# A change to a kernel

A Trainium2 kernel in raw Bass. Each change is traced through the code before it is run; then its result is given, and at the end why.

## The inputs

The reference program's inputs, by name, type and shape:

~~~text
x: float32 [16, 128, 512]
ctx_2048: float32 [16, 128, 512]
itok_B_779_1933: int32 [16]
L0_ffn_gate_w: float32 [8, 512]
L0_ffn_w1: float32 [8, 1024, 512]
L0_ffn_w2: float32 [8, 512, 1024]
L0_ffn_w3: float32 [8, 1024, 512]
~~~

## The kernel

This version passes the check below. Parts that the changes do not touch are left out, as marked.

~~~python
from contextlib import ExitStack
import numpy as np
import concourse.bass as bass
from concourse import mybir
ALU = mybir.AluOpType
ACT = mybir.ActivationFunctionType
F32 = mybir.dt.float32
BF16 = mybir.dt.bfloat16
I32 = mybir.dt.int32
U32 = mybir.dt.uint32
AX_X = mybir.AxisListType.X
P = 128
LOOP_FIRST, LOOP_LAST = 2, 6
LEAD = 4
ENGINE_STEPS = {"prep": 10, "keys": 4, "z": 4, "route_a": 6, "route_b": 5}
class Batch:
    def __init__(self, pair, parity, low, high):
        self.pair, self.parity = pair, parity
        self.low, self.high = low, high
    @property
    def n(self):
        return self.pair * 2 + self.parity
    def plus(self, k):
        p = self.parity + k
        return Batch(self.pair + p // 2, p % 2, self.low + k, self.high + k)
    def within(self, first, last):
        inside = first <= self.low and self.high <= last
        assert inside or self.high < first or self.low > last
        return inside
class Steps:
    def __init__(self, wait, sem, index, each):
        self.wait, self.sem, self.index, self.each, self.done = wait, sem, index, each, 0
    def step(self, instruction):
        self.done += 1
        instruction.then_inc(self.sem, 1)
        self.wait(self.sem, self.index * self.each + self.done)
    def end(self):
        assert self.done == self.each, (self.done, self.each)
def build(nc, x, ctx_kv, lengths, wpack, gate_t, out):
    B, HD, L = x.shape
    LK = ctx_kv.shape[2]
    H = 8
    DH = HD // H
    E, _, WLEN = wpack.shape
    D = L
    I = WLEN // (3 * D // P)
    KD, KI = D // P, I // P
    assert WLEN == KD * I * 2 + KI * D and HD == P and L == LK == 512
    SCALE = 1.0 / (64 ** 0.5 * float(np.log(20)))
    EPS = 1e-5
    TOK = B * P
    REG = TOK + P
    T = (2 * TOK + E * (P - 1)) // P
    SURE = 2 * TOK // P
    CH = 1024
    NCH = WLEN // CH
    CH2 = 2 * CH
    NCH2 = WLEN // CH2
    NCH_UP = 2 * KD * I // CH2
    KROWS, MROW = 6 * DH, 6 * DH
    ROW = D + 2
    OWN = 6
    pd = nc.dram_tensor("parts_dram", [B, 2, P, 6, L], BF16, kind="Internal").ap()
    zs = nc.dram_tensor("slots_dram", [E * REG, ROW], F32, kind="Internal").ap()
    ys = nc.dram_tensor("expert_out_dram", [T * P, D], F32, kind="Internal").ap()
    sums_dram = nc.dram_tensor("sums_dram", [B, H, L], F32, kind="Internal").ap()
    recips_dram = nc.dram_tensor("recips_dram", [B, H, L], F32, kind="Internal").ap()
    maxima_dram = nc.dram_tensor("maxima_dram", [B, 2, H * L], BF16, kind="Internal").ap()
    with ExitStack() as cx:
        def sb(name, shape, dt):
            return cx.enter_context(nc.sbuf_tensor(name, shape, dt))
        def pb(name, shape, dt=F32):
            return cx.enter_context(nc.psum_tensor(name, shape, dt))
        def sem(name):
            return cx.enter_context(nc.semaphore(name))
        xres = sb("xres", [P, B, L], F32)
        W = sb("W", [P, 2 * 2 * WLEN], BF16)
        stage = sb("stage", [P, 2, CH], F32)
        ident = sb("ident", [P, P], F32)
        numbers = sb("numbers", [P, E], F32)
        first_rows = sb("first_rows", [P, E], F32)
        margin = sb("margin", [P, 2], F32)
        experts2 = sb("experts2", [P, B, 2], F32)
        rows = sb("rows", [P, B, 2], F32)
        half = 2 * WLEN
        probs = W[:, half:half + 16384].bitcast(F32).rearrange("p (b j k q) -> p b j k q", b=2, j=4, k=2)
        ks = W[:, half + 16384:half + 24576].rearrange("p (b h k) -> p b h k", b=2, h=H)
        U = sb("U", [P, 11264], F32)
# ... lines 89 to 115 left out
        zsc = sb("zsc", [P, 4], F32)
        gw = sb("gw", [P, KD, E], F32)
        sorted8 = sb("sorted8", [P, E], F32)
        order8 = sb("order8", [P, E], U32)
        masks = sb("masks", [P, 2, E], F32)
        place = sb("place", [P, 3, E], F32)
        maskb = sb("maskb", [P, E], BF16)
        mask_sum = sb("mask_sum", [P, E], BF16)
        ltri = sb("ltri", [P, P], BF16)
        onesb = sb("onesb", [P, P], BF16)
        idx = sb("idx", [P, 2, 2], I32)
        tio_i = sb("tio_i", [P, T + 1], I32)
        tio = sb("tio", [P, 2, T + 1], F32)
        tile_at = sb("tile_at", [P, B], F32)
# ... lines 130 to 133 left out
        last_b = sb("last_b", [P, B], BF16)
# ... lines 135 to 138 left out
        fidx = sb("fidx", [P, B, 2], I32)
        small = U[:, 8192:9216]
        t3 = U[:, 7168:7168 + T * (E - 1)].rearrange("p (t e) -> p t e", e=E - 1)
        c3 = U[:, 7680:7680 + 2 * B * E].rearrange("p (n e) -> p n e", e=E)
        k3 = U[:, 7936:7936 + E * B].rearrange("p (e k) -> p e k", k=B)
        tiles, cum, tbase, base, delta, zero_rows = (small[:, n * E:(n + 1) * E] for n in range(6))
        row_t = small[:, 192:192 + T]
        at_base = small[:, 256:256 + 2 * B]
        until = norm[:, 0:B * B].rearrange("p (b k) -> p b k", k=B)
# ... lines 148 to 163 left out
        misc = pb("misc", [P, 512])
        up = [[p1[0][:, 0:512], p1[1][:, 0:512]], [p1[0][:, 512:1024], p1[1][:, 512:1024]]]
        names = """setup numbered consts rows_set gate_in len_in ln_ready sb_ready table_chain
# ... lines 167 to 169 left out
            gate_ready gate_used mask_ready rank_ready rank_used idx_ready rec_ready st1_steps
            st2_steps st1_ready st2_ready prep_done z_ready mt_ready m_steps m_ready chunk_steps
            chunk2_steps w_ready w_up_ready tab_ready zero_out tiles_done x_hi x_lo up_ready silu_done h_ready
            h_hi h_lo yb_ready pool_held dve_held sp_held act_held comb_steps comb_done own_steps own_done own_out out_done last_ready last_counted needs_ready row_gate margin_ready row_steps gate_steps row_read rows_zero zero_act
            attn_done cnt_ready zero_ready tables_done cv_zero table_prep""".split()
        S = {n: sem(n) for n in names}
        loads = [sem(f"loads{i}") for i in range(2)]
# ... lines 177 to 183 left out
        y_out = [sem(f"y_out{i}") for i in range(2)]
        g_in = [sem(f"g_in{i}") for i in range(B)]
        def slots(engine, body):
            for b in range(-3, 2 * LOOP_FIRST):
                body(Batch(b // 2, b % 2, b, b))
            with engine.Fori(LOOP_FIRST, LOOP_LAST) as i:
                for par in range(2):
                    body(Batch(i, par, 2 * LOOP_FIRST + par, 2 * LOOP_LAST - 2 + par))
            for b in range(2 * LOOP_LAST, B + 2):
                body(Batch(b // 2, b % 2, b, b))
        def gathered(b):
            return in_w[:, b] if b < 12 else in_u[:, b - 12]
        N_CONST = 9
# ... lines 197 to 201 left out
            def reload(b, half_h):
                heads = slice(4 * half_h, 4 * half_h + 4)
                for n, stacked in enumerate((qs, ks)):
                    sp.dma_start(stacked[0:KROWS, b.parity, heads, :],
                                 pd[bass.ds(b.n, 1), n, 4 * DH * half_h:4 * DH * (half_h + 1)].rearrange(
                                     "o (h d) c q -> (o d c) h q", h=4)).then_inc(st_in[b.parity][half_h], 16)
            def store_parts(b, n):
                dst = pd[bass.ds(b.n, 1), n].rearrange("o p c q -> (o p) c q")
                src = parts[:, b.parity]
                for first, count, part in ((0, 3, 0), (3, 2, 1), (5, 1, 2)):
                    values = src[:, 0:count, :] if n == 0 else \
                        src[:, 3 + part:4 + part, :].to_broadcast([P, count, L])
                    sp.dma_start(dst[:, first:first + count, :], values).then_inc(S[("queries_out", "keys_out")[n]], 16)
# ... lines 215 to 281 left out
            def load_row(t, par, later=True):
                if later:
                    sp.wait_ge(S["row_read"], t - 1)
                    sp.nop().then_inc(S["sp_held"], 1)
                r = sp.value_load(tab[0:1, 0, bass.ds(t, 1)], min_val=0, max_val=E * REG - P)
                sp.dma_start(xrow[:, par, :], zs[bass.ds(r, P), :]).then_inc(xrow_in[par], 16)
            def turn_x(t, par, first=False):
                sp.wait_ge(S["x_lo"], t + 1)
                if not first:
                    sp.wait_ge(S["up_ready"], t * 2 - 2)
                sp.nop().then_inc(S["sp_held"], 1)
                sp.dma_start_transpose(xT[:, par].rearrange("p s k t -> p (s k) t"),
                                       xb[:, :, :].rearrange("p s d -> p (s d)")).then_inc(xt_in[par], 16)
            def turn_h(t, par, first=False):
                for n in range(2):
                    sp.wait_ge(S["h_lo"], t * 2 + n + 1)
                    if not first and n == 0:
                        sp.nop().then_inc(S["sp_held"], 1)
                        sp.wait_ge(S["tiles_done"], t)
                    sp.nop().then_inc(S["sp_held"], 1)
                    sp.dma_start_transpose(hT[:, par, n].rearrange("p s k t -> p (s k) t"),
                                           hb[:, n].rearrange("p s i -> p (s i)")).then_inc(ht_in[n], 16)
            def store_tile(t, par):
                sp.wait_ge(S["yb_ready"], t + 1)
                sp.dma_start(ys[bass.ds(t * P, P), :], yb[:, par, :]).then_inc(y_out[par], 16)
            def step(t, par, first=False, x=True, row=True):
                turn_h(t, par, first)
                if x:
                    turn_x(t + 2, par)
                if row:
                    load_row(t + 4, par)
                if not first:
                    store_tile(t - 1, 1 - par)
# ... lines 315 to 339 left out
        def _(pool):
            g = nc.gpsimd
            def hold(semaphore, value):
                pool.wait_ge(semaphore, value)
                g.nop().then_inc(S["pool_held"], 1)
# ... lines 345 to 368 left out
            def high_low(steps, dst_hi, dst_lo, src, tmp=None, moving=False):
                if moving:
                    steps.step(g.tensor_tensor(dst_hi, src, zero[:, :].to_broadcast(src.shape), ALU.add))
                else:
                    steps.step(g.tensor_scalar(dst_hi, src, 1.0, 0.0, ALU.mult, ALU.add))
                steps.step(g.tensor_tensor(tmp if tmp is not None else dst_lo, src, dst_hi, ALU.subtract))
            def split_chunk(n, n_pair, par):
                steps = Steps(hold, S["chunk_steps"], n, 2)
                hold(w_in[par], n_pair * 16 + 16)
                col = n * CH
                high_low(steps, W[:, bass.ds(col, CH)], W[:, bass.ds(col + WLEN, CH)], stage[:, par, :], moving=True)
                steps.end()
            def slot(b):
# ... lines 382 to 434 left out
                if pv2.within(0, B - 1):
                    hold(S["idx_ready"], b.n - 1)
                    g.tensor_copy(z[:, b.parity, D + 1:D + 2],
                                  experts2[:, bass.ds(pv2.n, 1), 0:1].rearrange("p o a -> p (o a)")) \
                        .then_inc(S["row_steps"], 1)
                    hold(S["row_steps"], b.n - 1)
                    hold(S["row_gate"], b.n - 1)
                    for a in range(2):
                        pool.indirect_dma_start(
                            out=zs[:, :], out_offset=bass.IndirectOffsetOnAxis(ap=idx[:, b.parity, a:a + 1], axis=0),
                            in_=z[:, b.parity, :], in_offset=None).then_inc(slots_out[b.parity], 16)
                if b.within(0, 0):
                    g.memset(z[:, 0, :], 0.0).then_inc(S["rows_zero"], 1)
                    hold(S["rows_zero"], 1)
                    pool.dma_start(zs[0:P, :], z[:, 0, :]).then_inc(S["zero_out"], 16)
                    for t in range(SURE, T):
                        pool.dma_start(ys[t * P:(t + 1) * P, :], z[:, 0, 0:D]).then_inc(S["zero_out"], 16)
# ... lines 452 to 473 left out
            def load(e, ch):
                pool.dma_start(stage2[:, ch % 2, :], wpack[bass.ds(e, 1), :, ch * CH2:(ch + 1) * CH2].rearrange(
                    "o p c -> p (o c)")).then_inc(w2_in[ch % 2], 16)
# ... lines 477 to 513 left out
            def gather(b):
                for par in range(2):
                    stored = pool.value_load(btab[0:1, par, b:b + 1], min_val=16, max_val=16 * ((T + 1) // 2))
                    hold(y_out[par], stored)
                for a in range(2):
                    pool.indirect_dma_start(
                        out=gathered(b)[:, a, :], out_offset=None, in_=ys[:, :],
                        in_offset=bass.IndirectOffsetOnAxis(ap=fidx[:, b, a:a + 1], axis=0)) \
                        .then_inc(g_in[b], 16)
            def combine(b):
                hold(g_in[b], 32)
                if b == 0:
                    hold(S["x1_kept"], B)
                g.tensor_tensor(xres[:, b, :], xres[:, b, :], gathered(b)[:, 0, :], ALU.add) \
                    .then_inc(S["own_steps"], 1)
                hold(S["own_steps"], b + 1)
                g.tensor_tensor(xres[:, b, :], xres[:, b, :], gathered(b)[:, 1, :], ALU.add) \
                    .then_inc(S["own_done"], 1)
            def put_out(b):
                hold(S["own_done"], b + 1)
                pool.dma_start(out[b:b + 1].rearrange("o p d -> p o d"), xres[:, b:b + 1, :]) \
                    .then_inc(S["own_out"], 16)
# ... lines 536 to 542 left out
        def _(act):
# ... lines 544 to 548 left out
            def slot(b):
                nb, pv, pv2 = b.plus(1), b.plus(-1), b.plus(-2)
                full, behind = b.within(0, B - 1), pv.within(0, B - 1)
                if b.within(-2, -2):
                    act.wait_ge(S["consts"], 2)
                    for rows_ in (W[96:128, half + 16384:half + 24576], U[96:128, 0:4096].bitcast(BF16)):
                        s.activation(rows_, zero[96:128, 0:1].to_broadcast([32, 8192]), ACT.Copy) \
                            .then_inc(S["rows_set"], 1)
                    act.wait_ge(S["rows_set"], 3)
                    s.activation(ks[MROW:MROW + 2], ks[MROW:MROW + 2], ACT.Copy, bias=1.0).then_inc(S["rows_set"], 1)
                def exps(w, us_):
                    if not full:
                        return
                    for u in us_:
                        j, kk = u // 2, u % 2
                        if u == 0 and (w >= 2 or b.within(1, B - 1)):
                            act.wait_ge(S["pv_done"], b.n * 4 + (w - 1))
                        act.wait_ge(S["scores_ready"], b.n * 32 + (8 * w + u + 1))
                        s.activation(probs[:, w % 2, j, kk, :], sc[u % 2][:, :], ACT.Exp) \
                            .then_inc(S["exp_done"], 1)
                def take_out(bb, gr):
                    act.wait_ge(S["pv_done"], bb.n * 4 + 2 * gr + 2)
                    if bb.within(1, B - 1):
                        act.wait_ge(S["u_ready"], bb.n)
                        act.wait_ge(S["sums_out"], bb.n * 32)
                    s.activation(og[:, gr, :], ob[:, :], ACT.Copy).then_inc(S["og_ready"], 1)
# ... lines 575 to 590 left out
                if pv.within(0, B - 1):
                    act.wait_ge(S["u_ready"], b.n)
                    if pv.within(1, B - 1):
                        act.wait_ge(S["z_ready"], b.n - 1)
                        s.nop().then_inc(S["act_held"], 1)
                        act.wait_ge(S["x1_kept"], b.n - 1)
                    s.activation(us[:, :], misc[:, :], ACT.Copy).then_inc(S["us_ready"], 1)
                exps(1, range(4, 8))
                if pv2.within(0, B - 1):
                    act.wait_ge(S["margin_ready"], b.n - 1)
                    s.activation(z[:, b.parity, D:D + 1], margin[:, b.parity:b.parity + 1], ACT.Exp) \
                        .then_inc(S["row_gate"], 1)
                exps(2, range(6))
                if full:
# ... lines 605 to 614 left out
            def x_high(t, par, first=False):
                act.wait_ge(xrow_in[par], (t - par) * 8 + 16)
                if not first:
                    act.wait_ge(xt_in[1 - par], (t - 1 - (1 - par)) * 8 + 16)
                s.activation(xb[:, 0, :], xrow[:, par, 0:D], ACT.Copy).then_inc(S["x_hi"], 1)
            def tile(t, par, first=False, x=True):
                if not first:
                    act.wait_ge(S["h_ready"], t * 2)
                for n in range(2):
                    act.wait_ge(S["up_ready"], t * 2 + n + 1)
                    s.activation(act_g[:, n * 512:(n + 1) * 512], up[n][0], ACT.Silu).then_inc(S["silu_done"], 1)
                if x:
                    x_high(t + 2, par)
# ... lines 628 to 641 left out
        def _(dve):
            v = nc.vector
            dve.wait_ge(S["ln_ready"], 2)
            v.tensor_scalar(sb_col[:, :], sb_col[:, :], SCALE, None, ALU.mult).then_inc(S["sb_ready"], 1)
            def number():
                dve.wait_ge(S["consts"], N_CONST)
                st = Steps(dve.wait_ge, S["table_chain"], 0, 7)
                dve.wait_ge(S["numbered"], 1)
                st.step(v.tensor_copy(tio[:, 0, :], tio_i[:, :]))
                st.step(v.tensor_copy(numbers[:, :], tio_i[:, 0:E]))
                st.step(v.tensor_scalar(first_rows[:, :], numbers[:, :], float(REG), None, ALU.mult))
                st.step(v.tensor_scalar(tio[:, 1, :], tio[:, 0, :], float(P), None, ALU.mult))
                st.step(v.tensor_copy(tile_at[:, :], tio[:, 1, 0:B]))
                st.step(v.memset(tile_at[:, 0:1], -1.0))
                st.step(v.tensor_tensor(upto[:, :, :], numbers[:, :].unsqueeze(2).to_broadcast([P, E, E]),
                                        numbers[:, :].unsqueeze(1).to_broadcast([P, E, E]), ALU.is_ge))
                st.end()
            def slot(b):
                nb, pv, pv2, ahead2 = b.plus(1), b.plus(-1), b.plus(-2), b.plus(2)
                def maxima(ks_):
                    for i in ks_:
                        k = (i + LEAD) % 16
                        bb = nb if i + LEAD < 16 else ahead2
                        if not bb.within(0, B - 1):
                            continue
                        if k == 0 and bb.within(2, B - 1):
                            dve.wait_ge(S["mt_ready"], bb.n - 1)
                        dve.wait_ge(S["p1_ready"], bb.n * 16 + (k + 1))
                        v.tensor_reduce(nm[:, bb.parity, 2 * k:2 * k + 2],
                                        p1[k % 2][:, :].rearrange("p (c k) -> p c k", c=2), AX_X, ALU.max,
                                        negate=True).then_inc(S["p1_used"], 1)
                routes = pv2.within(0, B - 1)
                maxima(range(0, 2))
                if routes:
                    a_steps = Steps(dve.wait_ge, S["route_a_steps"], pv2.n, ENGINE_STEPS["route_a"])
                    dve.wait_ge(S["gate_ready"], b.n - 1)
                    two = experts2[:, bass.ds(pv2.n, 1), :].rearrange("p o a -> p (o a)")
                    v.nop().then_inc(S["dve_held"], 1)
                    a_steps.step(v.max(sorted8[:, :], misc[:, 0:E]))
                    v.nop().then_inc(S["dve_held"], 1)
                    a_steps.step(v.max_index(order8[:, :], sorted8[:, :], misc[:, 0:E]))
                    v.nop().then_inc(S["gate_used"], 1)
                maxima(range(2, 3))
                if routes:
                    a_steps.step(v.tensor_tensor(margin[:, b.parity:b.parity + 1], sorted8[:, 1:2], sorted8[:, 0:1],
                                                 ALU.subtract))
                    v.nop().then_inc(S["margin_ready"], 1)
                    a_steps.step(v.tensor_copy(two, order8[:, 0:2]))
                    a_steps.step(v.tensor_tensor(masks[:, :, :], numbers[:, :].unsqueeze(1).to_broadcast([P, 2, E]),
                                                 two.unsqueeze(2).to_broadcast([P, 2, E]), ALU.is_equal))
                    a_steps.step(v.tensor_tensor(maskb[:, :], masks[:, 0, :], masks[:, 1, :], ALU.add))
                    a_steps.end()
                    v.nop().then_inc(S["mask_ready"], 1)
                maxima(range(3, 6))
                if pv.within(0, B - 1):
                    dve.wait_ge(S["den_in"], b.n * 16)
                    if pv.within(1, B - 1):
# ... lines 699 to 701 left out
                if lb.within(0, B - 1):
# ... lines 703 to 709 left out
                    dve.wait_ge(S["st1_steps"], b.n + 4)
                    v.nop().then_inc(S["dve_held"], 1)
                    v.bn_aggr(mv1[:, lb.parity, :], st1[:, :]).then_inc(S["st1_ready"], 1)
                maxima(range(6, 8))
                if routes:
                    b_steps = Steps(dve.wait_ge, S["route_b_steps"], pv2.n, ENGINE_STEPS["route_b"])
                    dve.wait_ge(S["rank_ready"], b.n - 1)
                    b_steps.step(v.tensor_tensor(place[:, 2, :], misc[:, 0:E], first_rows[:, :], ALU.add))
                    v.nop().then_inc(S["rank_used"], 1)
                    b_steps.step(v.tensor_tensor(mask_sum[:, :], mask_sum[:, :], maskb[:, :], ALU.add))
                    b_steps.step(v.tensor_tensor(place[:, 0:2, :], masks[:, :, :],
                                                 place[:, 2, :].unsqueeze(1).to_broadcast([P, 2, E]), ALU.mult))
                maxima(range(8, 9))
                if routes:
                    row = rows[:, bass.ds(pv2.n, 1), :].rearrange("p o a -> p (o a)")
                    b_steps.step(v.tensor_reduce(row, place[:, 0:2, :], AX_X, ALU.add))
                    if b.within(4, B + 1):
                        dve.wait_ge(slots_out[pv2.parity], pv2.pair * 32)
                    v.nop().then_inc(S["dve_held"], 1)
                    b_steps.step(v.tensor_copy(idx[:, b.parity, :], row))
                    b_steps.end()
                    v.nop().then_inc(S["idx_ready"], 1)
                maxima(range(9, 10))
                if b.within(-3, -3):
                    k_steps = Steps(dve.wait_ge, S["keys_steps"], 0, ENGINE_STEPS["keys"])
                    pt = parts[:, 0]
                    k_steps.step(v.tensor_copy(pt[:, 3, :], cin[:, 0, :]))
# ... lines 737 to 741 left out
                if b.within(-3, -3):
# ... lines 743 to 750 left out
                    q_steps.end()
                    v.nop().then_inc(S["prep_steps"], ENGINE_STEPS["prep"] - 4)
                    v.nop().then_inc(S["prep_done"], 1)
                if b.within(-2, -2):
                    v.memset(mask_sum[:, :], 0.0).then_inc(S["rows_set"], 1)
                    number()
                maxima(range(10, 12))
                if nb.within(0, B - 1):
                    dve.wait_ge(S["mt_ready"], b.n + 2)
                    if nb.within(1, B - 1):
                        dve.wait_ge(S["m_out"], b.n * 16 + 16)
                    v.tensor_copy(mrow[:, 0, :], misc[0:32, 0:P]).then_inc(S["m_steps"], 1)
                    dve.wait_ge(S["m_steps"], b.n + 2)
                    v.tensor_tensor(mrow[:, 1, :], misc[0:32, 0:P], mrow[:, 0, :], ALU.subtract) \
# ... lines 765 to 783 left out
            def take_y(t, par, early=False):
                dve.wait_ge(S["tiles_done"], t + 2)
                if not early:
                    dve.wait_ge(y_out[par], (t - par) * 8)
                v.tensor_scalar(yb[:, par, :], ob[:, :], gates[:, bass.ds(t, 1)], None, ALU.mult).then_inc(S["yb_ready"], 1)
            def x_low(t, par):
                dve.wait_ge(S["x_hi"], t + 1)
                v.tensor_tensor(xb[:, 1, :], xrow[:, par, 0:D], xb[:, 0, :], ALU.subtract).then_inc(S["x_lo"], 1)
            def row_gates(t, par):
# ... lines 793 to 796 left out
                v.tensor_scalar(total[:, :], other, 1.0, None, ALU.add).then_inc(S["row_read"], 1)
                dve.wait_ge(S["row_read"], t + 1)
                v.nop().then_inc(S["dve_held"], 1)
                v.reciprocal(total[:, :], total[:, :]).then_inc(S["gate_steps"], 1)
                dve.wait_ge(S["gate_steps"], t * 3 + 2)
                v.nop().then_inc(S["dve_held"], 1)
                v.tensor_scalar(own, own, total[:, 0:1], None, ALU.mult).then_inc(S["gate_steps"], 1)
                dve.wait_ge(S["gate_steps"], t * 3 + 3)
                v.nop().then_inc(S["dve_held"], 1)
            st = Steps(dve.wait_ge, S["table_chain"], 1, 7)
            link = st.step
            dve.wait_ge(S["pv_done"], 4 * B)
            chosen = experts2[:, :, :].rearrange("p b a -> p (b a)").unsqueeze(2)
            link(v.tensor_tensor(c3, numbers[:, :].unsqueeze(1).to_broadcast([P, 2 * B, E]),
                                 chosen.to_broadcast([P, 2 * B, E]), ALU.is_equal))
            link(v.tensor_tensor(last_b[:, :], c3[:, 0:2 * B:2, E - 1], c3[:, 1:2 * B:2, E - 1], ALU.add))
            v.nop().then_inc(S["last_ready"], 1)
            dve.wait_ge(S["cnt_ready"], 1)
            cnt = misc[:, 0:E]
            link(v.tensor_tensor(zero_rows, cnt, first_rows[:, :], ALU.add))
            link(v.tensor_copy(etab[:, 0, 1:E], zero_rows[:, 1:E]))
            link(v.tensor_scalar(etab[:, 0, 0:1], zero_rows[:, 0:1], float(P), None, ALU.max))
            v.nop().then_inc(S["zero_ready"], 1)
            link(v.tensor_tensor(k3, cnt.unsqueeze(2).to_broadcast([P, E, B]),
                                 tile_at[:, :].unsqueeze(1).to_broadcast([P, E, B]), ALU.is_gt))
            link(v.tensor_reduce(tiles, k3, AX_X, ALU.add))
            link(v.tensor_tensor(upto[:, :, :], upto[:, :, :], tiles.unsqueeze(1).to_broadcast([P, E, E]), ALU.mult))
# ... lines 824 to 840 left out
            link(v.scalar_tensor_tensor(base, tbase, -float(P), first_rows[:, :], ALU.mult, ALU.add))
            link(v.tensor_tensor(c3, c3, base.unsqueeze(1).to_broadcast([P, 2 * B, E]), ALU.mult))
            link(v.tensor_reduce(at_base, c3, AX_X, ALU.add))
            link(v.tensor_tensor(fidx[:, :, :], rows[:, :, :],
                                 at_base.rearrange("p (b a) -> p b a", a=2), ALU.subtract))
            x_low(0, 0)
            link(v.tensor_copy(before_last[:, :], cum[:, E - 2:E - 1]))
            v.nop().then_inc(S["tables_done"], 1)
            def tile(t, par, first=False, early=False, x=True):
                for n in range(2):
                    gated, silu = up[n][1], act_g[:, n * 512:(n + 1) * 512]
# ... lines 852 to 854 left out
                    v.tensor_tensor(hb[:, n, 0, :], gated, silu, ALU.mult).then_inc(S["h_hi"], 1)
# ... lines 856 to 862 left out
                    v.tensor_tensor(hb[:, n, 1, :], gated, hb[:, n, 0, :], ALU.subtract).then_inc(S["h_lo"], 1)
# ... lines 864 to 908 left out
        def _(pe):
# ... lines 910 to 912 left out
            def slot(b):
# ... lines 914 to 931 left out
                def score(w, u):
                    j, kk = u // 2, u % 2
                    h, kc = 4 * (w // 2) + j, 2 * (w % 2) + kk
                    if w == 0 and u == 0:
                        if b.within(0, 0):
                            pe.wait_ge(S["rows_set"], 4)
                        pe.wait_ge(S["m_in"], b.n * 16 + 16)
                    if w or u >= 2 or b.within(1, B - 1):
                        pe.wait_ge(S["exp_done"], b.n * 32 + (8 * w + u - 1))
                    m.matmul(sc[u % 2][:, :], ks[:, b.parity, h, kc * P:(kc + 1) * P], qs[:, b.parity, h, :],
                             start=True, stop=True).then_inc(S["scores_ready"], 1)
                def values(bb, w, kk):
                    pe.wait_ge(S["exp_done"], bb.n * 32 + (8 * w + 7 + kk))
# ... lines 945 to 958 left out
                for w in range(4):
                    for u in range(8):
# ... lines 961 to 1002 left out
                        if (w, u) == (1, 6) and pv2.within(0, B - 1):
                            pe.wait_ge(*reader)
                            pe.wait_ge(S["mask_ready"], b.n - 1)
                            m.matmul(misc[:, 0:E], ltri[:, :], maskb[:, :], start=True, stop=False)
                            m.matmul(misc[:, 0:E], onesb[:, :], mask_sum[:, :], start=False, stop=True) \
                                .then_inc(S["rank_ready"], 1)
                            reader = (S["rank_used"], b.n - 1)
                        if (w, u) == (3, 0) and ahead:
                            pe.wait_ge(S["p1_used"], b.n * 16 + 32)
                            if reader:
                                pe.wait_ge(*reader)
                            m.transpose(misc[:, 0:P], nm[:, nb.parity, :], ident[:, :]).then_inc(S["mt_ready"], 1)
                            reader = (S["m_ready"], b.n + 2)
                        if u % 4 == 3:
# ... lines 1017 to 1019 left out
            m.nop().then_inc(S["attn_done"], 1)
            pe.wait_ge(S["rank_used"], B)
            pe.wait_ge(S["route_b_steps"], ENGINE_STEPS["route_b"] * B)
            m.matmul(misc[:, 0:E], onesb[:, :], mask_sum[:, :], start=True, stop=True).then_inc(S["cnt_ready"], 1)
            pe.wait_ge(S["last_ready"], 1)
            m.matmul(sc[0][:, 0:B], onesb[:, :], last_b[:, :], start=True, stop=True).then_inc(S["last_counted"], 1)
            def split_products(bank, part_of, w_off, n_chunks, stride, col):
                for k in range(n_chunks):
                    for n, (s_part, w_part) in enumerate(((0, 0), (0, 1), (1, 0))):
                        at_w = w_off + (w_part * WLEN + col + k * stride)
                        ins = m.matmul(bank, part_of(s_part, k), W[:, bass.ds(at_w, 512)],
                                       start=(k == 0 and n == 0), stop=(k == n_chunks - 1 and n == 2))
                return ins
            def half_of(t):
                e = pe.value_load(tab[0:1, 1, bass.ds(t, 1)], min_val=0, max_val=1)
                return e * half
# ... lines 1036 to 1051 left out
            def down_tile(t, par, first=False):
                ready = pe.value_load(tab[0:1, 2, bass.ds(t, 1)], min_val=1, max_val=E)
                off = half_of(t)
                pe.wait_ge(S["w_ready"], ready)
                for n in range(2):
                    pe.wait_ge(ht_in[n], t * 16 + 16)
                if not first:
                    pe.wait_ge(S["yb_ready"], t)
                ins = split_products(ob[:, :], lambda s_part, k: hT[:, par, k // 4, s_part, k % 4, :], off, KI, D,
                                     2 * KD * I)
                ins.then_inc(S["tiles_done"], 1)
# ... lines 1063 to 1100 left out
def kernel(x, ctx_2048, itok_B_779_1933, L0_ffn_gate_w, L0_ffn_w1, L0_ffn_w2, L0_ffn_w3):
    import concourse.bacc as _bacc
    from concourse.bass_utils import run_bass_kernel_spmd as _run
    def chunked(w):
        w = np.asarray(w)
        e, o, i = w.shape
        return w.transpose(0, 2, 1).reshape(e, i // P, P, o).transpose(0, 2, 1, 3).reshape(e, P, i // P * o)
# ... lines 1108 to 1116 left out
    args = [nc.dram_tensor(n, a.shape, mybir.dt.from_np(a.dtype), kind="ExternalInput").ap() for n, a in arrays.items()]
    out = nc.dram_tensor("out_dram", arrays["x_dram"].shape, F32, kind="ExternalOutput").ap()
# ... lines 1119 to 1122 left out
~~~

## The check

Each version is built for the chip and then run in the instruction-level simulator with its race detector on. The run must end, and the outputs must be finite and agree with the reference within bounds. A version can fail by a data race, a semaphore race, a deadlock, NaN or inf, wrong values, a read of memory that it has not written, or a refusal by the build. The simulator fills memory that was never written with NaN and refuses most reads of bytes that still belong to an earlier tile. The race detector takes semaphore waits and drains, with what follows from them, as order. Queue order serves between TensorE's matmuls and transposes, except in the row-tile case below; on another engine it does not order a compute instruction's write after an earlier compute instruction's read, whatever the distance. It also counts as data races, when nothing orders them, two engines on one PSUM bank and 32-partition quadrant, reads included; two matmuls from different row tiles of one tiling mode into one bank and quadrant; and two Pool instructions in which different Q7 cores both read or both write the same 16 partitions, the cores being counted from each operand's start partition. A wait on an engine's compute instruction covers its earlier compute instructions. Most reads of SBUF or PSUM bytes last written under another tensor's name are refused, padding included.

## Change 1, to the kernel above

~~~diff
--- before.py
+++ after.py
@@ -12,7 +12,7 @@
 P = 128
 LOOP_FIRST, LOOP_LAST = 2, 6
 LEAD = 4
-ENGINE_STEPS = {"prep": 10, "keys": 4, "z": 4, "route_a": 6, "route_b": 5}
+ENGINE_STEPS = {"prep": 10, "keys": 4, "z": 4, "route_a": 3, "route_b": 3}
 class Batch:
     def __init__(self, pair, parity, low, high):
         self.pair, self.parity = pair, parity
@@ -79,9 +79,8 @@
         ident = sb("ident", [P, P], F32)
         numbers = sb("numbers", [P, E], F32)
         first_rows = sb("first_rows", [P, E], F32)
-        margin = sb("margin", [P, 2], F32)
-        experts2 = sb("experts2", [P, B, 2], F32)
-        rows = sb("rows", [P, B, 2], F32)
+        routed = sb("routed", [P, 2, 2, E], I32)
+        chosen = sb("chosen", [P, B, 2, 2], F32)
         half = 2 * WLEN
         probs = W[:, half:half + 16384].bitcast(F32).rearrange("p (b j k q) -> p b j k q", b=2, j=4, k=2)
         ks = W[:, half + 16384:half + 24576].rearrange("p (b h k) -> p b h k", b=2, h=H)
@@ -116,14 +115,10 @@
         zsc = sb("zsc", [P, 4], F32)
         gw = sb("gw", [P, KD, E], F32)
         sorted8 = sb("sorted8", [P, E], F32)
-        order8 = sb("order8", [P, E], U32)
-        masks = sb("masks", [P, 2, E], F32)
-        place = sb("place", [P, 3, E], F32)
-        maskb = sb("maskb", [P, E], BF16)
-        mask_sum = sb("mask_sum", [P, E], BF16)
+        masks = sb("masks", [P, 2, 3, E], BF16)
+        place = sb("place", [P, 2, E], F32)
         ltri = sb("ltri", [P, P], BF16)
         onesb = sb("onesb", [P, P], BF16)
-        idx = sb("idx", [P, 2, 2], I32)
         tio_i = sb("tio_i", [P, T + 1], I32)
         tio = sb("tio", [P, 2, T + 1], F32)
         tile_at = sb("tile_at", [P, B], F32)
@@ -141,7 +136,7 @@
         t3 = U[:, 7168:7168 + T * (E - 1)].rearrange("p (t e) -> p t e", e=E - 1)
         c3 = U[:, 7680:7680 + 2 * B * E].rearrange("p (n e) -> p n e", e=E)
         k3 = U[:, 7936:7936 + E * B].rearrange("p (e k) -> p e k", k=B)
-        tiles, cum, tbase, base, delta, zero_rows = (small[:, n * E:(n + 1) * E] for n in range(6))
+        tiles, cum, tbase, base, delta, zero_rows, cnt_e = (small[:, n * E:(n + 1) * E] for n in range(7))
         row_t = small[:, 192:192 + T]
         at_base = small[:, 256:256 + 2 * B]
         until = norm[:, 0:B * B].rearrange("p (b k) -> p b k", k=B)
@@ -170,7 +165,7 @@
             gate_ready gate_used mask_ready rank_ready rank_used idx_ready rec_ready st1_steps
             st2_steps st1_ready st2_ready prep_done z_ready mt_ready m_steps m_ready chunk_steps
             chunk2_steps w_ready w_up_ready tab_ready zero_out tiles_done x_hi x_lo up_ready silu_done h_ready
-            h_hi h_lo yb_ready pool_held dve_held sp_held act_held comb_steps comb_done own_steps own_done own_out out_done last_ready last_counted needs_ready row_gate margin_ready row_steps gate_steps row_read rows_zero zero_act
+            h_hi h_lo yb_ready pool_held dve_held sp_held act_held comb_steps comb_done own_steps own_done own_out out_done last_ready last_counted needs_ready row_gate top_ready row_steps gate_steps row_read rows_zero zero_act
             attn_done cnt_ready zero_ready tables_done cv_zero table_prep""".split()
         S = {n: sem(n) for n in names}
         loads = [sem(f"loads{i}") for i in range(2)]
@@ -184,12 +179,7 @@
         y_out = [sem(f"y_out{i}") for i in range(2)]
         g_in = [sem(f"g_in{i}") for i in range(B)]
         def slots(engine, body):
-            for b in range(-3, 2 * LOOP_FIRST):
-                body(Batch(b // 2, b % 2, b, b))
-            with engine.Fori(LOOP_FIRST, LOOP_LAST) as i:
-                for par in range(2):
-                    body(Batch(i, par, 2 * LOOP_FIRST + par, 2 * LOOP_LAST - 2 + par))
-            for b in range(2 * LOOP_LAST, B + 2):
+            for b in range(-3, B + 2):
                 body(Batch(b // 2, b % 2, b, b))
         def gathered(b):
             return in_w[:, b] if b < 12 else in_u[:, b - 12]
@@ -435,13 +425,16 @@
                 if pv2.within(0, B - 1):
                     hold(S["idx_ready"], b.n - 1)
                     g.tensor_copy(z[:, b.parity, D + 1:D + 2],
-                                  experts2[:, bass.ds(pv2.n, 1), 0:1].rearrange("p o a -> p (o a)")) \
+                                  routed[:, b.parity, 0, 0:1]) \
                         .then_inc(S["row_steps"], 1)
-                    hold(S["row_steps"], b.n - 1)
+                    g.tensor_copy(chosen[:, bass.ds(pv2.n, 1), :, :].rearrange("p o n a -> p (o n) a"),
+                                  routed[:, b.parity, :, 0:2]) \
+                        .then_inc(S["row_steps"], 1)
+                    hold(S["row_steps"], b.n * 2 - 2)
                     hold(S["row_gate"], b.n - 1)
                     for a in range(2):
                         pool.indirect_dma_start(
-                            out=zs[:, :], out_offset=bass.IndirectOffsetOnAxis(ap=idx[:, b.parity, a:a + 1], axis=0),
+                            out=zs[:, :], out_offset=bass.IndirectOffsetOnAxis(ap=routed[:, b.parity, 1, a:a + 1], axis=0),
                             in_=z[:, b.parity, :], in_offset=None).then_inc(slots_out[b.parity], 16)
                 if b.within(0, 0):
                     g.memset(z[:, 0, :], 0.0).then_inc(S["rows_zero"], 1)
@@ -554,7 +547,7 @@
                     for rows_ in (W[96:128, half + 16384:half + 24576], U[96:128, 0:4096].bitcast(BF16)):
                         s.activation(rows_, zero[96:128, 0:1].to_broadcast([32, 8192]), ACT.Copy) \
                             .then_inc(S["rows_set"], 1)
-                    act.wait_ge(S["rows_set"], 3)
+                    act.wait_ge(S["rows_set"], 2)
                     s.activation(ks[MROW:MROW + 2], ks[MROW:MROW + 2], ACT.Copy, bias=1.0).then_inc(S["rows_set"], 1)
                 def exps(w, us_):
                     if not full:
@@ -597,8 +590,8 @@
                     s.activation(us[:, :], misc[:, :], ACT.Copy).then_inc(S["us_ready"], 1)
                 exps(1, range(4, 8))
                 if pv2.within(0, B - 1):
-                    act.wait_ge(S["margin_ready"], b.n - 1)
-                    s.activation(z[:, b.parity, D:D + 1], margin[:, b.parity:b.parity + 1], ACT.Exp) \
+                    act.wait_ge(S["top_ready"], b.n - 1)
+                    s.activation(z[:, b.parity, D:D + 1], sorted8[:, 0:1], ACT.Exp, bias=sorted8[:, 1:2], scale=-1.0) \
                         .then_inc(S["row_gate"], 1)
                 exps(2, range(6))
                 if full:
@@ -645,10 +638,11 @@
             v.tensor_scalar(sb_col[:, :], sb_col[:, :], SCALE, None, ALU.mult).then_inc(S["sb_ready"], 1)
             def number():
                 dve.wait_ge(S["consts"], N_CONST)
-                st = Steps(dve.wait_ge, S["table_chain"], 0, 7)
+                st = Steps(dve.wait_ge, S["table_chain"], 0, 8)
                 dve.wait_ge(S["numbered"], 1)
                 st.step(v.tensor_copy(tio[:, 0, :], tio_i[:, :]))
                 st.step(v.tensor_copy(numbers[:, :], tio_i[:, 0:E]))
+                st.step(v.tensor_scalar(masks[:, 0, 2, :], numbers[:, :], float(REG // P), None, ALU.mult))
                 st.step(v.tensor_scalar(first_rows[:, :], numbers[:, :], float(REG), None, ALU.mult))
                 st.step(v.tensor_scalar(tio[:, 1, :], tio[:, 0, :], float(P), None, ALU.mult))
                 st.step(v.tensor_copy(tile_at[:, :], tio[:, 1, 0:B]))
@@ -671,28 +665,31 @@
                                         p1[k % 2][:, :].rearrange("p (c k) -> p c k", c=2), AX_X, ALU.max,
                                         negate=True).then_inc(S["p1_used"], 1)
                 routes = pv2.within(0, B - 1)
-                maxima(range(0, 2))
+                maxima(range(0, 3))
                 if routes:
                     a_steps = Steps(dve.wait_ge, S["route_a_steps"], pv2.n, ENGINE_STEPS["route_a"])
+                    order = routed[:, b.parity, 0, :].bitcast(U32)
                     dve.wait_ge(S["gate_ready"], b.n - 1)
-                    two = experts2[:, bass.ds(pv2.n, 1), :].rearrange("p o a -> p (o a)")
+                    if b.within(3, B + 1):
+                        v.nop().then_inc(S["dve_held"], 1)
+                        dve.wait_ge(S["row_gate"], b.n - 2)
                     v.nop().then_inc(S["dve_held"], 1)
                     a_steps.step(v.max(sorted8[:, :], misc[:, 0:E]))
-                    v.nop().then_inc(S["dve_held"], 1)
-                    a_steps.step(v.max_index(order8[:, :], sorted8[:, :], misc[:, 0:E]))
+                    v.nop().then_inc(S["top_ready"], 1)
+                    if b.within(4, B + 1):
+                        v.nop().then_inc(S["dve_held"], 1)
+                        dve.wait_ge(S["row_steps"], b.n * 2 - 6)
+                        v.nop().then_inc(S["dve_held"], 1)
+                    a_steps.step(v.max_index(order, sorted8[:, :], misc[:, 0:E]))
                     v.nop().then_inc(S["gate_used"], 1)
-                maxima(range(2, 3))
+                maxima(range(3, 4))
                 if routes:
-                    a_steps.step(v.tensor_tensor(margin[:, b.parity:b.parity + 1], sorted8[:, 1:2], sorted8[:, 0:1],
-                                                 ALU.subtract))
-                    v.nop().then_inc(S["margin_ready"], 1)
-                    a_steps.step(v.tensor_copy(two, order8[:, 0:2]))
-                    a_steps.step(v.tensor_tensor(masks[:, :, :], numbers[:, :].unsqueeze(1).to_broadcast([P, 2, E]),
-                                                 two.unsqueeze(2).to_broadcast([P, 2, E]), ALU.is_equal))
-                    a_steps.step(v.tensor_tensor(maskb[:, :], masks[:, 0, :], masks[:, 1, :], ALU.add))
+                    a_steps.step(v.tensor_tensor(masks[:, b.parity, 0:2, :],
+                                                 numbers[:, :].unsqueeze(1).to_broadcast([P, 2, E]),
+                                                 routed[:, b.parity, 0, 0:2].unsqueeze(2).to_broadcast([P, 2, E]), ALU.is_equal))
                     a_steps.end()
                     v.nop().then_inc(S["mask_ready"], 1)
-                maxima(range(3, 6))
+                maxima(range(4, 6))
                 if pv.within(0, B - 1):
                     dve.wait_ge(S["den_in"], b.n * 16)
                     if pv.within(1, B - 1):
@@ -714,19 +711,20 @@
                 if routes:
                     b_steps = Steps(dve.wait_ge, S["route_b_steps"], pv2.n, ENGINE_STEPS["route_b"])
                     dve.wait_ge(S["rank_ready"], b.n - 1)
-                    b_steps.step(v.tensor_tensor(place[:, 2, :], misc[:, 0:E], first_rows[:, :], ALU.add))
+                    b_steps.step(v.tensor_tensor(place[:, :, :], masks[:, b.parity, 0:2, :],
+                                                 misc[:, 0:E].unsqueeze(1).to_broadcast([P, 2, E]), ALU.mult))
                     v.nop().then_inc(S["rank_used"], 1)
-                    b_steps.step(v.tensor_tensor(mask_sum[:, :], mask_sum[:, :], maskb[:, :], ALU.add))
-                    b_steps.step(v.tensor_tensor(place[:, 0:2, :], masks[:, :, :],
-                                                 place[:, 2, :].unsqueeze(1).to_broadcast([P, 2, E]), ALU.mult))
                 maxima(range(8, 9))
                 if routes:
-                    row = rows[:, bass.ds(pv2.n, 1), :].rearrange("p o a -> p (o a)")
-                    b_steps.step(v.tensor_reduce(row, place[:, 0:2, :], AX_X, ALU.add))
+                    with nc.allow_low_precision(reason="whole numbers up to 151 are exact in bfloat16"):
+                        b_steps.step(v.tensor_reduce(masks[:, 1 - b.parity, 2, :],
+                                                     masks[:, b.parity, :, :].rearrange("p n e -> p e n"),
+                                                     AX_X, ALU.add))
                     if b.within(4, B + 1):
                         dve.wait_ge(slots_out[pv2.parity], pv2.pair * 32)
-                    v.nop().then_inc(S["dve_held"], 1)
-                    b_steps.step(v.tensor_copy(idx[:, b.parity, :], row))
+                        v.nop().then_inc(S["dve_held"], 1)
+                    with nc.allow_low_precision(reason="whole numbers are exact in int32"):
+                        b_steps.step(v.tensor_reduce(routed[:, b.parity, 1, 0:2], place[:, :, :], AX_X, ALU.add))
                     b_steps.end()
                     v.nop().then_inc(S["idx_ready"], 1)
                 maxima(range(9, 10))
@@ -752,7 +750,6 @@
                     v.nop().then_inc(S["prep_steps"], ENGINE_STEPS["prep"] - 4)
                     v.nop().then_inc(S["prep_done"], 1)
                 if b.within(-2, -2):
-                    v.memset(mask_sum[:, :], 0.0).then_inc(S["rows_set"], 1)
                     number()
                 maxima(range(10, 12))
                 if nb.within(0, B - 1):
@@ -803,21 +800,23 @@
                 v.tensor_scalar(own, own, total[:, 0:1], None, ALU.mult).then_inc(S["gate_steps"], 1)
                 dve.wait_ge(S["gate_steps"], t * 3 + 3)
                 v.nop().then_inc(S["dve_held"], 1)
-            st = Steps(dve.wait_ge, S["table_chain"], 1, 7)
+            st = Steps(dve.wait_ge, S["table_chain"], 1, 8)
             link = st.step
             dve.wait_ge(S["pv_done"], 4 * B)
-            chosen = experts2[:, :, :].rearrange("p b a -> p (b a)").unsqueeze(2)
-            link(v.tensor_tensor(c3, numbers[:, :].unsqueeze(1).to_broadcast([P, 2 * B, E]),
-                                 chosen.to_broadcast([P, 2 * B, E]), ALU.is_equal))
-            link(v.tensor_tensor(last_b[:, :], c3[:, 0:2 * B:2, E - 1], c3[:, 1:2 * B:2, E - 1], ALU.add))
-            v.nop().then_inc(S["last_ready"], 1)
             dve.wait_ge(S["cnt_ready"], 1)
             cnt = misc[:, 0:E]
-            link(v.tensor_tensor(zero_rows, cnt, first_rows[:, :], ALU.add))
+            link(v.tensor_tensor(cnt_e, cnt, first_rows[:, :], ALU.subtract))
+            link(v.tensor_copy(zero_rows, cnt))
             link(v.tensor_copy(etab[:, 0, 1:E], zero_rows[:, 1:E]))
             link(v.tensor_scalar(etab[:, 0, 0:1], zero_rows[:, 0:1], float(P), None, ALU.max))
             v.nop().then_inc(S["zero_ready"], 1)
-            link(v.tensor_tensor(k3, cnt.unsqueeze(2).to_broadcast([P, E, B]),
+            dve.wait_ge(S["row_steps"], 2 * B)
+            link(v.tensor_tensor(c3.rearrange("p (b a) e -> p b a e", a=2),
+                                 numbers[:, :].unsqueeze(1).unsqueeze(1).to_broadcast([P, B, 2, E]),
+                                 chosen[:, :, 0, :].unsqueeze(3).to_broadcast([P, B, 2, E]), ALU.is_equal))
+            link(v.tensor_tensor(last_b[:, :], c3[:, 0:2 * B:2, E - 1], c3[:, 1:2 * B:2, E - 1], ALU.add))
+            v.nop().then_inc(S["last_ready"], 1)
+            link(v.tensor_tensor(k3, cnt_e.unsqueeze(2).to_broadcast([P, E, B]),
                                  tile_at[:, :].unsqueeze(1).to_broadcast([P, E, B]), ALU.is_gt))
             link(v.tensor_reduce(tiles, k3, AX_X, ALU.add))
             link(v.tensor_tensor(upto[:, :, :], upto[:, :, :], tiles.unsqueeze(1).to_broadcast([P, E, E]), ALU.mult))
@@ -841,7 +840,7 @@
             link(v.scalar_tensor_tensor(base, tbase, -float(P), first_rows[:, :], ALU.mult, ALU.add))
             link(v.tensor_tensor(c3, c3, base.unsqueeze(1).to_broadcast([P, 2 * B, E]), ALU.mult))
             link(v.tensor_reduce(at_base, c3, AX_X, ALU.add))
-            link(v.tensor_tensor(fidx[:, :, :], rows[:, :, :],
+            link(v.tensor_tensor(fidx[:, :, :], chosen[:, :, 1, :],
                                  at_base.rearrange("p (b a) -> p b a", a=2), ALU.subtract))
             x_low(0, 0)
             link(v.tensor_copy(before_last[:, :], cum[:, E - 2:E - 1]))
@@ -934,7 +933,7 @@
                     h, kc = 4 * (w // 2) + j, 2 * (w % 2) + kk
                     if w == 0 and u == 0:
                         if b.within(0, 0):
-                            pe.wait_ge(S["rows_set"], 4)
+                            pe.wait_ge(S["rows_set"], 3)
                         pe.wait_ge(S["m_in"], b.n * 16 + 16)
                     if w or u >= 2 or b.within(1, B - 1):
                         pe.wait_ge(S["exp_done"], b.n * 32 + (8 * w + u - 1))
@@ -1003,8 +1002,9 @@
                         if (w, u) == (1, 6) and pv2.within(0, B - 1):
                             pe.wait_ge(*reader)
                             pe.wait_ge(S["mask_ready"], b.n - 1)
-                            m.matmul(misc[:, 0:E], ltri[:, :], maskb[:, :], start=True, stop=False)
-                            m.matmul(misc[:, 0:E], onesb[:, :], mask_sum[:, :], start=False, stop=True) \
+                            m.matmul(misc[:, 0:E], ltri[:, :], masks[:, b.parity, 0, :], start=True, stop=False)
+                            m.matmul(misc[:, 0:E], ltri[:, :], masks[:, b.parity, 1, :], start=False, stop=False)
+                            m.matmul(misc[:, 0:E], onesb[:, :], masks[:, b.parity, 2, :], start=False, stop=True) \
                                 .then_inc(S["rank_ready"], 1)
                             reader = (S["rank_used"], b.n - 1)
                         if (w, u) == (3, 0) and ahead:
@@ -1020,7 +1020,7 @@
             m.nop().then_inc(S["attn_done"], 1)
             pe.wait_ge(S["rank_used"], B)
             pe.wait_ge(S["route_b_steps"], ENGINE_STEPS["route_b"] * B)
-            m.matmul(misc[:, 0:E], onesb[:, :], mask_sum[:, :], start=True, stop=True).then_inc(S["cnt_ready"], 1)
+            m.matmul(misc[:, 0:E], onesb[:, :], masks[:, B % 2, 2, :], start=True, stop=True).then_inc(S["cnt_ready"], 1)
             pe.wait_ge(S["last_ready"], 1)
             m.matmul(sc[0][:, 0:B], onesb[:, :], last_b[:, :], start=True, stop=True).then_inc(S["last_counted"], 1)
             def split_products(bank, part_of, w_off, n_chunks, stride, col):
~~~

### Trace

1. The diff in order.
   - ENGINE_STEPS: route_a 6→3, route_b 5→3.
   - Buffers: margin, experts2, rows, order8, maskb, mask_sum and idx go. routed [P,2,2,E] I32, chosen [P,B,2,2] F32, masks [P,2,3,E] BF16 and place [P,2,E] come. cnt_e becomes the seventh view of small.
   - Semaphores: margin_ready becomes top_ready.
   - slots(): fully unrolled, no Fori.
   - Pool: two copies per batch on row_steps; the scatter offsets come from routed.
   - ACT: rows_set wait 3→2; Exp reads sorted8 with bias and scale.
   - DVE: number() has 8 steps; maxima are regrouped; routes a and b are rewritten; the mask_sum memset goes; the tail is reordered.
   - PE: rows_set wait 4→3; three rank matmuls; the count reads masks[:, B % 2, 2, :].

2. Sizes. WLEN = 12I with D=512. REG = (B+1)*128 and the low-precision reason's 151 fit B=16, E=8: 7*17 = 119, plus 32. The space change is a few hundred bytes downwards, so no sum is needed.

3. Unrolling. The old edges already used Batch(b//2, b%2, b, b), and the new range -3..17 covers the same indices. For b=4, pair is 2 and parity 0, which is what Fori gave with i=2. The bodies take integers, as the peeled slots did. Every index and wait keeps its value.

4. Step counts. Route a: max, max_index, masks = 3. Route b: place, tally reduce, row reduce = 3. number(): tio, numbers, masks tally, first_rows, tio row 1, tile_at, memset, upto = 8, and the tail starts at index 1 with each 8, so its first wait is 9. PE waits route_b_steps for 3*16 = 48. All agree.

5. rows_set. Increments are two ACT fills, then the ACT bias copy: 3. ACT waits for 2 before the third and PE for 3. The removed increment was the DVE memset of mask_sum. Did that wait protect anything else? The third ACT write covers rows the first fill wrote, so ACT's own increments suffice. The new tally row reaches PE through mask_ready, behind stepped DVE work.

6. Tally by hand. number() writes masks[:,0,2] = 17e. Slot 2 (parity 0): PE adds ltri·m0 + ltri·m1 + ones·tally, where ones·17e = 128*17e = REG*e, so misc is rank plus first row. The product with the masks, summed, gives what the old code got by adding first_rows. The reduce over n of the "p e n" view sums three rows into masks[:,1,2]. Slot 3 reads parity 1 and writes parity 0. The last slot, 17, writes masks[:,0,2]; PE reads B % 2 = 0. Each partition adds at most 1 per expert per batch, so the maximum is 119+16 = 135, exact in bfloat16.

7. Can a mask write overtake a PE read? Slot b writes masks[:,1-par,2], which PE read in slot b-1. DVE waited there for rank_ready ≥ b-2, carried by the last of that slot's three matmuls. Rows 0:2 of par were read by PE in slot b-2, closed likewise. DVE's own reads are closed by each step's wait.

8. The matmul group: start=True first, then two with start False, all on misc[:, 0:E], after waiting on `reader`. By the Trainium skill's PSUM page the first clears the bits and the others accumulate. The group is not interleaved with another one.

9. sorted8 is single-buffered, now read by ACT. Slot 3: DVE waits row_gate ≥ 1, which ACT raises in slot 2 (its wait there: top_ready ≥ 1). Slot 9: row_gate ≥ 7 against ACT's seventh in slot 8. Slot 17: ≥ 15, from slot 16. The overwrite is ordered. ScalarE computes func(scale*in+bias), so exp(-s0+s1), the same value as exp(margin). Both operands are [P,1] fp32 in SBUF and legal.

10. Does the Exp write of z column D still follow the old scatter of that parity? top_ready follows gate_ready, as margin_ready did, and the gate product depends on z of the same batch. That chain is partly in lines left out, but the new signal sits behind the same wait.

11. routed. max_index in slot 4 overwrites parity 0, row 0, read by Pool in slot 2. The wait is row_steps ≥ 4*2-6 = 2, both copies of slot 2. Slot 10: ≥ 14; Pool's slot 8 ends at 14. Slot 17: ≥ 28; slot 15 ends at 28. Row 1 is read by the scatters too: slot 4 waits slots_out[0] ≥ 32, both DMAs of slot 2. Slots 2 and 3 write each parity first. The bitcast stays under one tensor name.

12. Pool. Slot b: idx_ready ≥ b-1, two copies, then row_steps ≥ 2b-2: slot 2 gives 2, slot 17 gives 32. Both copies span all partitions from 0, so each Q7 core keeps its own 16. The chosen view "p (o n) a" is [P,2,2], matching routed[:, par, :, 0:2]. Integer to fp32 values stay below 2^24.

13. New cycles? DVE in slot b waits for ACT's slot b-1 and Pool's slot b-2. ACT's row_gate of slot b-1 needs scores and us of slot b-1, plus top_ready of slot b-1, all behind DVE's slot b-1 work. Pool's slot b-2 copies need idx_ready from DVE slot b-2. Both point backwards. maxima item 2 now precedes the gate wait: would PE wait for gate_used before its p1 item k=6? The PE placement is left out. The shown later user, rank, sits at unit 14 of 32, and 16 p1 items over 32 units put item 2 near unit 5. No cycle is shown.

14. Tail. DVE waits cnt_ready; PE raises it before waiting last_ready, so moving last_b behind it makes no loop. cnt is first_rows + counts: zero_rows copies it and cnt_e subtracts, as the old formulas need. cnt_e lies at small 48:56, below row_t at 192; views in the left-out lines are not known. DVE then waits row_steps ≥ 32, Pool's final total, before reading chosen. n=0 holds experts for c3, n=1 rows for fidx.

15. c3's tensor_tensor has three free dims (B,2,E); chosen steps 4,1,0. The Trainium skill calls the tensor_tensor layout three 3-D patterns and keeps the partition count in a separate field, so three free dims fit. The strided E-1 slices of c3 are unchanged.

16. Low precision: both add reductions with bf16 or int32 output stand inside allow_low_precision. The mask product mixes bf16 SBUF with one fp32 PSUM input, within the one-PSUM-input rule. max_index still writes eight 32-bit unsigned values.

17. Weighing. No fault is met in the printed lines. The riskiest new access is the shared routed buffer, rewritten by max_index while Pool may still copy from it. It is closed by `dve.wait_ge(S["row_steps"], b.n * 2 - 6)`. What remains uncertain is the hidden PE placement and the hidden views of small. The forecast is a pass.

Verdict before the run: it passes the check (chance of passing: 80 in 100).

### Result

The version passed the check.

## Why change 1 passed

A near version failed with a data race:

~~~text
RaceCondition: Single-core race (core 0)
WRITE(chosen) without proper synchronization with prior op READ(chosen) which is DVE instruction #484, but this WRITE is only synchronized with DVE instructions through #483.
Prior Instruction I-6440 : DVE TensorTensor wait:S[pv_done]>=64 out=[dt.float32@U_set+7680:[[11264, 128], [1, 256]]] in=[dt.float32@numbers_set:[[8, 128], [0, 16], [0, 2], [1, 8]], dt.float32@chosen_set:[[64, 128], [4, 16], [1, 2], [0, 8]]] op=AluOpType.is_equal  update:S[table_chain]++1
Current Instruction I-2534 :  PL TensorCopy out=[dt.float32@chosen_set+60:[[64, 128], [1, 4]]] in=[dt.int32@routed_set+16:[[32, 128], [8, 2], [1, 2]]]  update:S[row_steps]++1
~~~

From that version to this one:

~~~diff
--- before.py
+++ after.py
@@ -804,9 +804,4 @@
             link = st.step
             dve.wait_ge(S["pv_done"], 4 * B)
-            c4 = c3.rearrange("p (b a) e -> p b a e", a=2)
-            link(v.tensor_tensor(c4, numbers[:, :].unsqueeze(1).unsqueeze(1).to_broadcast([P, B, 2, E]),
-                                 chosen[:, :, 0, :].unsqueeze(3).to_broadcast([P, B, 2, E]), ALU.is_equal))
-            link(v.tensor_tensor(last_b[:, :], c3[:, 0:2 * B:2, E - 1], c3[:, 1:2 * B:2, E - 1], ALU.add))
-            v.nop().then_inc(S["last_ready"], 1)
             dve.wait_ge(S["cnt_ready"], 1)
             cnt = misc[:, 0:E]
@@ -816,4 +811,10 @@
             link(v.tensor_scalar(etab[:, 0, 0:1], zero_rows[:, 0:1], float(P), None, ALU.max))
             v.nop().then_inc(S["zero_ready"], 1)
+            dve.wait_ge(S["row_steps"], 2 * B)
+            link(v.tensor_tensor(c3.rearrange("p (b a) e -> p b a e", a=2),
+                                 numbers[:, :].unsqueeze(1).unsqueeze(1).to_broadcast([P, B, 2, E]),
+                                 chosen[:, :, 0, :].unsqueeze(3).to_broadcast([P, B, 2, E]), ALU.is_equal))
+            link(v.tensor_tensor(last_b[:, :], c3[:, 0:2 * B:2, E - 1], c3[:, 1:2 * B:2, E - 1], ALU.add))
+            v.nop().then_inc(S["last_ready"], 1)
             link(v.tensor_tensor(k3, cnt_e.unsqueeze(2).to_broadcast([P, E, B]),
                                  tile_at[:, :].unsqueeze(1).to_broadcast([P, E, B]), ALU.is_gt))
~~~

The easiest break is the tail's read of `chosen`. In the kernel before the change, DVE wrote `experts2` and `rows` itself and waited on its own steps, so `dve.wait_ge(S["pv_done"], 4 * B)` did not have to cover them. Now Pool writes `chosen`, after `hold(S["idx_ready"], b.n - 1)`. That orders Pool behind DVE's routing, but does not order DVE's later read behind Pool's copy.

The passing version puts `dve.wait_ge(S["row_steps"], 2 * B)` before the `is_equal` that fills `c3`. Two copies for each of 16 batches give 32, so the wait covers the last copy. The later `fidx` read of `chosen[:, :, 1, :]` follows it too.

The near version read `chosen` right after `pv_done` ≥ 64. Its message pairs I-6440, DVE #484, with Pool's I-2534, synchronized with DVE only through #483. The write at `chosen_set+60` is batch 15 (60/4), and `routed_set+16` is parity 1, so this is slot 17's copy.

The rule comes from the check and the message: a cross-engine read and write need a semaphore order. The move behind `cnt_ready` makes no loop, because PE raises `cnt_ready` before it waits for `last_ready`.

The trace in hindsight. The forecast was right. Step 14 decided it: it found the `row_steps` ≥ 32 wait before `chosen` is read. Step 17 ranked `routed` as riskiest, though the near run broke at `chosen`.

Step 2 is false: "a few hundred bytes downwards". The removed tensors, with the old masks and place, hold 504 bytes per partition; the new ones hold 128 + 256 + 96 + 64 = 544. The declared sizes grow by 40.

Step 13's "near unit 5" was a guess over left-out PE lines. Steps 10 and 14 also left doubts on unseen lines, the gate chain and the hidden views of `small`. The pass settles these for the simulator only; the chip was not run.

To carry over. When a table's writer moves from the reading engine to another engine, check that every later read waits for the new writer's final count, and that this wait stands after any signal the writer's engine needs first.
